# A change to a kernel

A Trainium2 kernel in raw Bass. Each change is traced through the code before it is run; then its result is given, and at the end why.

## The inputs

From the reference program:

~~~python
kernel_name = 'mk_gnn_resnorm_d4_gnn_r32_4dd994'
~~~

The reference program's inputs, by name, type and shape:

~~~text
x: float32 [3125, 64]
src: int32 [103125]
dst: int32 [103125]
edge_attr_3: float32 [103125, 3]
edge_attr_64: float32 [103125, 64]
L0_gnn_W: float32 [64, 128]
L0_gnn_attn_l: float32 [2, 64]
L0_gnn_attn_r: float32 [2, 64]
L0_gnn_bn_gamma: float32 [64]
L0_gnn_bn_beta: float32 [64]
L1_gnn_W_fc: float32 [256, 64]
L1_gnn_mu: float32 [4, 3]
L1_gnn_inv_sigma: float32 [4, 3]
L1_gnn_bias: float32 [64]
L3_gnn_W: float32 [64, 64]
L3_gnn_att_src: float32 [64]
L3_gnn_att_dst: float32 [64]
L3_gnn_bias: float32 [64]
~~~

## The kernel

This version passes the check below. Parts that the changes do not touch are left out, as marked.

~~~python
from contextlib import ExitStack
import concourse.bass as bass
from concourse import mybir
F32 = mybir.dt.float32
I32 = mybir.dt.int32
ALU = mybir.AluOpType
ACT = mybir.ActivationFunctionType
AX = mybir.AxisListType.X
N = 3125
E = 103125
D = 64
P = 128
J = 810
EP = P * J
NP = 125
NK = N // NP
G = 18
U = 5
NG = J // G
IT = NG // U
BIG = 1e37
EPS = 1e-5
SLOPE = 0.2
# ... lines 24 to 29 stand in the diff
        self.eng, self.sem, self.total, self.local, self.it, self.per = eng, sem, 0, 0, None, 0
    def link(self, ins):
        ins.then_inc(self.sem, 1)
        self.local += 1
        if self.it is None:
            self.total, self.local = self.total + 1, 0
            self.eng.wait_ge(self.sem, self.total)
        else:
            self.eng.wait_ge(self.sem, self.it * self.per + (self.total + self.local))
    def enter(self, it, per):
        self.it, self.per, self.local = it, per, 0
    def leave(self, iterations):
        assert self.local == self.per, (self.local, self.per)
        self.total += iterations * self.per
        self.it, self.local = None, 0
def gnn(nc, x, src, dst, attr3, attr64, w0, attn_l, attn_r, gamma, beta,
        w1, mu, inv_sigma, bias1, w3, att_src, att_dst, bias3, out):
    with ExitStack() as ctx:
        def sb(name, shape, dt=F32):
            return ctx.enter_context(nc.sbuf_tensor(name, shape, dt))
        def dram(name, shape, dt=F32):
            return nc.dram_tensor(name, shape, dt, kind="Internal").ap()
        def sem(name):
            return ctx.enter_context(nc.semaphore(name))
        dst_rows = dram("dst_rows", [P, J])
# ... lines 55 to 62 left out
        corr = ring_big[0:NP, 0:NK * 256]
# ... lines 64 to 76 left out
        drows = rows_big[0:NP, 0:DRING * J].rearrange("p (s c) -> p s c", s=DRING)
        ends = rows_big[0:NP, 0:NK * 256]
# ... lines 79 to 94 left out
        sel = sb("sel", [P, N])
        ident = sb("ident", [P, P])
# ... lines 97 to 101 left out
        xs = sb("xs", [NP, NK, D])
        xw = sb("xw", [NP, NK, D])
        xt = sb("xt", [NP, NK, D])
# ... lines 105 to 109 left out
        bound_i = sb("bound_i", [NP, NK], I32)
        startf = sb("startf", [NP, NK])
        nextf = sb("nextf", [NP, NK])
        has = sb("has", [NP, NK])
        norm = sb("norm", [NP, NK])
# ... lines 115 to 120 stand in the diff
        w03 = sb("w03", [D, 192])
        wst0 = sb("wst0", [P, D])
# ... lines 123 to 128 stand in the diff
        att3 = sb("att3", [D, 2])
        vecs = sb("vecs", [P, 6, D])
        feat_b = sb("feat_b", [NP, 4, D])
        mu_b = sb("mu_b", [P, 12])
        inv_b = sb("inv_b", [P, 12])
        mi_b = sb("mi_b", [P, 12])
        carry_t = sb("carry_t", [P, 4, P + 1])
        mc = sb("mc", [P, 2, P + 1])
# ... lines 137 to 139 left out
        carry = sb("carry", [P, 256])
        proj_t = sb("proj_t", [P, 2, P])
        st = sb("st", [NP, 12, NK])
        bn = sb("bn", [NP, 4, D])
        nexp_in = sb("nexp_in", [NP, 3, 2, NK])
        nexp = sb("nexp", [NP, 3, 2, NK])
        loop_logit = sb("loop_logit", [NP, NK])
        pt = [ctx.enter_context(nc.psum_tensor(f"pt{i}", [P, 512], F32)) for i in range(2)]
        pa = [ctx.enter_context(nc.psum_tensor(f"pa{i}", [P, 512], F32)) for i in range(4)]
        pb = [ctx.enter_context(nc.psum_tensor(f"pb{i}", [P, 512], F32)) for i in range(2)]
        dve_step = sem("dve_step")
        preset, dst_loaded, w_loaded, x_loaded, attr3_loaded = (sem(n) for n in (
            "preset", "dst_loaded", "w_loaded", "x_loaded", "attr3_loaded"))
        iota_done, total_ready, ident_ready = sem("iota_done"), sem("total_ready"), sem("ident_ready")
        dstf_ready, dst_stored, cross_ready = sem("dstf_ready"), sem("dst_stored"), sem("cross_ready")
        drow = [sem(f"drow{i}") for i in range(DRING)]
        drow_used, starts_ready, starts_stored, next_loaded, put_ready = (sem(n) for n in (
            "drow_used", "starts_ready", "starts_stored", "next_loaded", "put_ready"))
        zero_ready, zeroed, diag_ready, rows_bcast = (sem(n) for n in (
            "zero_ready", "zeroed", "diag_ready", "rows_bcast"))
        wt_psum, wt_copied, att_ready, vec_psum, vec_ready = (sem(n) for n in (
            "wt_psum", "wt_copied", "att_ready", "vec_psum", "vec_ready"))
        gauss_in, gauss_sq, gauss_sum, gauss_ready = (sem(n) for n in (
            "gauss_in", "gauss_sq", "gauss_sum", "gauss_ready"))
        ern_ready, ern_stored, er_first_in, er_put, er_loaded = (sem(n) for n in (
            "ern_ready", "ern_stored", "er_first_in", "er_put", "er_loaded"))
        x_ready, x_stored, sel_ready, negc_psum = (sem(n) for n in (
            "x_ready", "x_stored", "sel_ready", "negc_psum"))
        idx_loaded = [[sem(f"idx_loaded{l}_{s}") for s in range(U)] for l in range(4)]
        gathered = [[sem(f"gathered{l}_{s}") for s in range(U)] for l in range(4)]
        bond_loaded = [sem(f"bond_loaded{s}") for s in range(U)]
        slot_free = [sem(f"slot_free{l}") for l in range(4)]
        logits_ready = {l: sem(f"logits_ready{l}") for l in (0, 3)}
        w_ready = {l: sem(f"w_ready{l}") for l in (0, 3)}
        dec_ready = [sem(f"dec_ready{l}") for l in range(4)]
        scanned = [sem(f"scanned{l}") for l in range(4)]
        rows_copied = [sem(f"rows_copied{l}") for l in range(4)]
# ... lines 177 to 183 stand in the diff
        assert NG == U * IT and J == G * NG
        def wz3(k, ch=65):
            return wz[:, k, :].rearrange("p (f j) -> p f j", f=65)[:, 0:ch, :]
        def dec3(k, ch=65):
            return dec[:, k, :].rearrange("p (f j) -> p f j", f=65)[:, 0:ch, :]
        def run3(k, ch=65):
            return run[:, k, :].rearrange("p (f j) -> p f j", f=65)[:, 0:ch, :]
        def row_slot(l, r):
            w = ROWW[l]
            return rows_big[:, r * G * w:(r + 1) * G * w].rearrange("p (j c) -> p j c", c=w)
        def run_store(l, g):
# ... lines 195 to 203 stand in the diff
        CREDIT = [4, 2, 1, 2]
        ROW_USES = [(0, 3), (0, 2), (1, 3), (1, 2), (2, 3)]
        def agg_of(l):
            if l == 1:
                return ends[:, :].rearrange("p (k c) -> p k c", k=NK)
            w = 128 if l == 0 else 64
            return wz[0:NP, :, :].rearrange("p a c -> p (a c)")[:, 0:NK * w].rearrange("p (k c) -> p k c", k=NK)
        block = ctx.enter_context(nc.Block())
        @block.sync
        def _(sp):
# ... lines 214 to 219 left out
            sp.dma_start(xs[:, :, :], x.rearrange("(p k) f -> p k f", k=NK)).then_inc(x_loaded, 16)
            for t, a in ((w03[:, 0:128], w0), (w03[:, 128:192], w3),
# ... lines 222 to 235 left out
            sp.dma_start(dst_rows, dst_f[:, 1:J + 1]).then_inc(dst_stored, 16)
# ... lines 237 to 239 left out
            sp.wait_ge(cross_ready, 1)
# ... lines 241 to 267 left out
            for l in range(4):
# ... lines 269 to 277 left out
                if l < 3:
                    sp.wait_ge(x_ready, l + 1)
                    sp.dma_start(x_tab[l + 1].rearrange("(p k) f -> p k f", k=NK),
                                 (xw if l == 1 else xs)[:, :, :]).then_inc(x_stored, 16)
            sp.wait_ge(x_ready, 4)
            sp.dma_start(out.rearrange("(p k) f -> p k f", k=NK), xs[:, :, :]).then_inc(out_stored, 16)
            sp.wait_ge(out_stored, 16)
            sp.wait_ge(x_stored, 48)
            sp.wait_ge(dst_stored, 16)
# ... lines 287 to 294 left out
        def _(pool):
            nc.gpsimd.iota(nid[:, :], [[1, NK]], base=0, channel_multiplier=NK,
                           allow_small_or_imprecise_dtypes=True).then_inc(iota_done, 1)
            nc.gpsimd.iota(ident[:, :], [[1, P]], base=0, channel_multiplier=-1,
                           allow_small_or_imprecise_dtypes=True).then_inc(iota_done, 1)
# ... lines 300 to 313 stand in the diff
                for j in range(G):
                    nc.gpsimd.indirect_dma_start(
                        ring[:, s, j, 0:D], None, x_tab[l],
                        bass.IndirectOffsetOnAxis(ap=idx[:, s, j:j + 1], axis=0)).then_inc(gathered[l][s], 16)
            def scatter_er(n):
# ... lines 319 to 322 left out
                for k in range(NK):
                    nc.gpsimd.indirect_dma_start(
                        er_edges, bass.IndirectOffsetOnAxis(ap=put_i[:, k:k + 1], axis=0),
                        er_n[:, k, :], None).then_inc(er_put, 16)
                nc.gpsimd.indirect_dma_start(
                    er_first[:, :], None, er_tab,
                    bass.IndirectOffsetOnAxis(ap=dst_i[:, 1:2], axis=0)).then_inc(er_first_in, 16)
            for l in range(4):
                if l > 0:
# ... lines 332 to 339 stand in the diff
                        gather_group(l, it * 16 + 16, s)
                pool.wait_ge(row_free[l][0], 16 * (3 * IT + 1))
                pool.wait_ge(row_free[l][1], 16 * (2 * IT + 1))
# ... lines 343 to 349 stand in the diff
            nc.scalar.mul(wst0h[:, :], wst0[:, :], 0.5).then_inc(wt_copied, 1)
            act.wait_ge(wt_psum, 1)
            nc.scalar.copy(w0t[:, :], pb[0][:, 0:D]).then_inc(wt_copied, 1)
# ... lines 353 to 358 stand in the diff
            act.wait_ge(attr3_loaded, 16)
            for k in range(4):
                if k >= 2:
# ... lines 362 to 368 left out
            def decays(l, g, s):
                act.wait_ge(scanned[l], g * UNITS[l] + 1)
                if l in SOFT:
                    for h in range(UNITS[l]):
                        nc.scalar.copy(dec3(h)[:, :, 1:G + 1],
                                       wexp[:, s, 1, h:h + 1, :].broadcast_to([P, 65, G])).then_inc(dec_ready[l], 1)
                else:
                    flag = keep if l == 1 else neg
                    nc.scalar.copy(dec3(s % 2, D)[:, :, 1:G + 1],
                                   flag[:, bass.ds(g * G, G)].rearrange("p (a j) -> p a j", a=1)
                                   .broadcast_to([P, D, G])).then_inc(dec_ready[l], 1)
            def store_rows(l, g, it, s):
                before, per = ROW_USES[s]
                units, ch, stride = UNITS[l], CH[l], ROWW[l] // UNITS[l]
                slot = row_slot(l, s % 2)
                act.wait_ge(row_free[l][s % 2], it * (16 * per) + 16 * (before + 1))
                for k in range(units):
                    act.wait_ge(scanned[l], g * units + (k + 2))
# ... lines 387 to 393 left out
                act.wait_ge(rows_copied[l], g * (units * COPIES[l]) + (units * COPIES[l] + CREDIT[l]))
                act.dma_start(run_store(l, g), slot).then_inc(row_free[l][s % 2], 16)
            rounds = exps = roots = 0
            def node_exp(t, shape_in):
                act.wait_ge(exp_in, exps + 1)
                nc.scalar.activation(t, shape_in, ACT.Exp).then_inc(exp_ready, 1)
            def node_sqrt(t):
                act.wait_ge(sqrt_in, roots + 1)
                nc.scalar.activation(t, t, ACT.Sqrt).then_inc(sqrt_out, 1)
            for l in range(4):
                units = UNITS[l]
                nc.scalar.sem_inc(row_free[l][0], 16)
                nc.scalar.sem_inc(row_free[l][1], 16)
                nc.scalar.sem_inc(rows_copied[l], CREDIT[l])
                with nc.scalar.Fori(0, IT) as it:
                    for s in range(U):
                        g = it * U + s
                        if l in SOFT:
                            act.wait_ge(logits_ready[l], g + 1)
                            nc.scalar.activation(wexp[:, s, :, 0:units, :], wexp_in[:, s, :, 0:units, :],
# ... lines 414 to 416 left out
                        if l == 2:
                            act.wait_ge(gathered[2][s], it * (16 * G) + 16 * G)
                            nc.scalar.copy(wz3(s % 2, D)[:, :, 1:G + 1],
                                           ring[:, s, :, 0:D].rearrange("p j f -> p f j")).then_inc(slot_free[2], 1)
                        store_rows(l, g, it, s)
                if l in SOFT:
# ... lines 423 to 447 stand in the diff
            nc.tensor.matmul(pa[0][:, 0:256], ones[:, :], diag[:, 0:2, :].rearrange("p a b -> p (a b)"),
                             start=True, stop=True).then_inc(rows_bcast, 1)
            pe.wait_ge(w_loaded, 16 * 15)
            nc.tensor.transpose(pb[0][:, 0:D], w03[:, 0:128], ident[0:D, 0:D])
            nc.tensor.transpose(pb[0][0:D, D:2 * D], w03[:, 128:192], ident[0:D, 0:D])
# ... lines 453 to 460 stand in the diff
            for v in range(4, 6):
                last = nc.tensor.matmul(pb[1][:, v * D:(v + 1) * D], attb[0:D, v, :], w3t[:, :], start=True, stop=True)
            last.then_inc(vec_psum, 1)
            rounds = stats = 0
            for l in range(4):
                units, ch, w = UNITS[l], CH[l], ROWW[l]
                stride = w // units
                pe.wait_ge(tail_ready, l + 1)
                if l in SOFT:
                    nc.tensor.matmul(pt[0][:, 0:units * P], ones[:, :],
                                     diag[:, 0:units, :].rearrange("p a b -> p (a b)"), start=True, stop=True)
                for k in range(units):
                    last = nc.tensor.transpose(pb[0][0:ch, k * P:(k + 1) * P],
# ... lines 474 to 485 stand in the diff
                    for b in range(NK):
                        last = nc.tensor.matmul(pt[1][0:NP, b:b + 1], sel[:, b::NK], ones[:, 0:1],
                                                start=True, stop=True)
                    last.then_inc(negc_psum, 1)
                pe.wait_ge(carry_ready, l + 1)
                for b0, b1 in bank_blocks(l):
                    if rounds >= 4:
                        pe.wait_ge(corr_copied, rounds - 3)
                    for b in range(b0, b1):
                        last = nc.tensor.matmul(pa[rounds % 4][0:NP, (b - b0) * w:(b - b0 + 1) * w],
                                                sel[:, b::NK], carry[:, 0:w], start=True, stop=True)
                    last.then_inc(corr_psum, 1)
                    rounds += 1
                if not NPROJ[l]:
# ... lines 500 to 507 stand in the diff
                    if n >= 2:
# ... lines 509 to 524 stand in the diff
                        nc.tensor.matmul(pb[0][0:NP, 0:D], ones[0:NP, 0:NP], bn[:, 0, :],
                                         start=True, stop=True).then_inc(stat_sum, 1)
        @block.vector
        def _(dve):
# ... lines 529 to 534 left out
            v.memset(carry_t[:, :, 0:1], 0.0)
            v.memset(mc[:, :, 0:1], -BIG)
# ... lines 537 to 539 left out
            v.sem_inc(zero_ready, 1)
            v.sem_inc(slot_free[0], U)
# ... lines 542 to 546 left out
            v.sem_inc(dstf_ready, 1)
            first, last = dst_f[:, 1:2], dst_f[:, J:J + 1]
# ... lines 549 to 560 left out
            v.sem_inc(diag_ready, 1)
# ... lines 562 to 574 left out
            v.sem_inc(cross_ready, 1)
# ... lines 576 to 581 left out
            v.sem_inc(att_ready, 1)
            link(v.scalar_tensor_tensor(mi_b[:, :], mu_b[:, :], -1.0, inv_b[:, :], ALU.mult, ALU.mult))
            v.sem_inc(gauss_in, 1)
            link(v.tensor_scalar(sel[:, :], sel[:, :], first, fl(TAKE), ALU.is_equal, ALU.mult))
            v.sem_inc(sel_ready, 1)
# ... lines 587 to 594 left out
            v.sem_inc(ern_ready, 1)
            for k in range(NK):
                dve.wait_ge(drow[k % DRING], 16 * (k // DRING + 1))
                v.tensor_scalar(drows[:, k % DRING, :], drows[:, k % DRING, :], nid[:, k:k + 1], None,
                                ALU.is_lt, ALU.add, accum_out=below[:, k:k + 1]).then_inc(drow_used, 1)
            dve.wait_ge(drow_used, NK)
            link(v.scalar_tensor_tensor(startf[:, :], cross[:, :], float(J), below[:, :], ALU.mult, ALU.add))
            link(v.tensor_copy(start_i[:, :], startf[:, :]))
            v.sem_inc(starts_ready, 1)
            dve.wait_ge(next_loaded, 16)
            link(v.tensor_copy(nextf[:, :], next_i[:, :]))
            deg, t0, t1 = st[:, 2, :], st[:, 3, :], st[:, 4, :]
            v.tensor_scalar(t1, nextf[:, :], -1.0, 0.0, ALU.add, ALU.max)
            link(v.tensor_tensor(deg, nextf[:, :], startf[:, :], ALU.subtract))
# ... lines 609 to 614 stand in the diff
            link(v.tensor_tensor(t0, t0, t1, ALU.add))
            link(v.tensor_copy(put_i[:, :], t0))
            v.sem_inc(put_ready, 1)
            for k in range(4):
# ... lines 619 to 621 left out
                v.sem_inc(gauss_sum, 1)
            def expand_er(n, heads):
                dve.wait_ge(er_loaded, 16 * n)
                dve.wait_ge(er_first_in, 16 * n)
                for h in range(heads):
# ... lines 627 to 629 left out
                link(v.memset(mxv[:, :, 0:1], -BIG))
            def prepare(l):
# ... lines 632 to 634 left out
                for k in range(2):
                    ins = v.memset(dec3(k)[:, :, 0:1], -BIG if op_max else 0.0)
                link(ins)
                v.sem_inc(scanned[l], 1)
            def logits(l, g, it, s):
                heads = UNITS[l]
# ... lines 641 to 646 left out
                for h in range(heads):
                    ins = v.tensor_tensor(prod[:, h, :, :], ring[:, s, :, 0:D],
# ... lines 649 to 654 left out
                for h in range(heads):
                    ins = v.tensor_tensor_scan(mxv[:, h, bass.ds(g * G + 1, G)], neg[:, bass.ds(g * G, G)],
# ... lines 657 to 663 left out
                v.tensor_tensor(wexp_in[:, s, 1, 0:heads, :], wexp_in[:, s, 1, 0:heads, :], now,
                                ALU.subtract).then_inc(logits_ready[l], 1)
            def scans(l, g, s):
                units, ch = UNITS[l], CH[l]
                if l in SOFT:
                    dve.wait_ge(w_ready[l], g + 1)
                if l != 2:
                    for k in range(units):
                        weight = wexp[:, s, 0, k:k + 1, :] if l in SOFT else gauss[:, k:k + 1, bass.ds(g * G, G)]
                        ins = v.tensor_tensor(wz3(k, ch)[:, :, 1:G + 1], ring[:, s, :, 0:ch].rearrange("p j f -> p f j"),
                                              weight.broadcast_to([P, ch, G]), ALU.mult)
                    link(ins)
                    v.sem_inc(slot_free[l], 1)
                else:
                    dve.wait_ge(slot_free[2], g + (U + 1))
                def keep_last(k):
                    to = wz3((s + 1) % U % 2 if l == 2 else k, ch)
                    dve.wait_ge(scanned[l], g * units + (k + 2))
                    return v.tensor_copy(to[:, :, 0:1], run3(k % 2, ch)[:, :, G:G + 1])
                for k in range(units):
                    if l in SOFT or k == 0:
                        dve.wait_ge(dec_ready[l], g * (units if l in SOFT else 1) + ((k if l in SOFT else 0) + 1))
                    dve.wait_ge(rows_copied[l], g * (units * COPIES[l]) + (k * COPIES[l] + 1))
# ... lines 687 to 689 left out
                    v.tensor_tensor_scan(run[:, k % 2, 0:ch * (G + 1)], d, z, 0.0, *ops).then_inc(scanned[l], 1)
# ... lines 691 to 719 left out
            def carries(l):
                nonlocal n_exp
                units, ch = UNITS[l], CH[l]
                if l in SOFT:
                    for h in range(units):
                        ins = v.tensor_scalar(diag[:, h, :], ident[:, :], mxv[:, h, J:J + 1], None, ALU.mult)
                    link(ins)
                v.sem_inc(tail_ready, 1)
                dve.wait_ge(tails_t, l + 1)
                tails = pb[0]
                if l in SOFT:
                    mrow = pt[0][:, 0:units * P].rearrange("p (h b) -> p h b", h=units)
                    for h in range(units):
                        ins = v.tensor_tensor_scan(mc[:, h, 1:P + 1], negpass_b[:, :], mrow[:, h, :], -BIG,
# ... lines 734 to 736 left out
                    link(v.tensor_tensor(cexp_in[:, 0, 0:units, :], mc[:, 0:units, 0:P],
                                         negpass_b[:, :].rearrange("p (a b) -> p a b", a=1)
                                         .broadcast_to([P, units, P]), ALU.add))
                    v.tensor_tensor(cexp_in[:, 0, 0:units, :], cexp_in[:, 0, 0:units, :], mc[:, 0:units, 1:P + 1],
                                    ALU.subtract).then_inc(exp_in, 1)
                    n_exp += 1
                    dve.wait_ge(exp_ready, n_exp)
                    for h in range(units):
                        ins = v.tensor_tensor(tail_s[0:ch, h, :], tails[0:ch, h * P:(h + 1) * P], cexp[0:ch, 1, h, :],
                                              ALU.mult)
                    link(ins)
                    for h in range(units):
                        ins = v.tensor_tensor_scan(carry_t[0:ch, h, 1:P + 1], cexp[0:ch, 0, h, :], tail_s[0:ch, h, :],
                                                   0.0, ALU.mult, ALU.add)
                else:
                    for k in range(units):
                        ins = v.tensor_tensor_scan(
                            carry_t[0:ch, k, 1:P + 1], (negpass_b if l == 2 else pass_b)[0:ch, :],
                            tails[0:ch, k * P:(k + 1) * P], -BIG if l == 2 else 0.0,
# ... lines 756 to 802 stand in the diff
                n_root += 1
                dve.wait_ge(sqrt_out, n_root)
                link(v.reciprocal(t, t))
            def free_slots(l):
# ... lines 807 to 832 stand in the diff
            carries(0)
# ... lines 834 to 845 stand in the diff
            dve.wait_ge(stat_sum, 1)
            link(v.tensor_scalar(bn[:, 1, :], pb[0][0:NP, 0:D], 1.0 / N, None, ALU.mult))
            link(v.tensor_tensor(xw[:, :, :], xw[:, :, :], bf(bn[:, 1, :]), ALU.subtract))
            link(v.tensor_tensor(xt[:, :, :], xw[:, :, :], xw[:, :, :], ALU.mult))
            link(v.tensor_reduce(bn[:, 0, :], xt[:, :, :].rearrange(by_f), AX, ALU.add))
            v.sem_inc(stat_ready, 1)
            dve.wait_ge(stat_sum, 2)
            link(v.tensor_scalar(bn[:, 2, :], pb[0][0:NP, 0:D], 1.0 / N, EPS, ALU.mult, ALU.add))
            root(bn[:, 2, :])
            link(v.tensor_tensor(bn[:, 2, :], bn[:, 2, :], feat_b[:, 0, :], ALU.mult))
# ... lines 856 to 862 stand in the diff
            loop_plain(1)
            carries(1)
# ... lines 865 to 881 stand in the diff
            carries(2)
            corr2 = corr[:, 0:NK * D].rearrange("p (k f) -> p k f", k=NK)
            ends2 = ends[:, 0:NK * D].rearrange("p (k f) -> p k f", k=NK)
# ... lines 885 to 897 stand in the diff
            node_dot(st[:, 2, :], vecs[0:NP, 4, :])
            link(v.tensor_tensor(st[:, 2, :], st[:, 2, :], er_n[:, :, 0], ALU.add))
            link(v.scalar_tensor_tensor(loop_logit[:, :], st[:, 2, :], SLOPE, st[:, 2, :], ALU.mult, ALU.max))
            expand_er(2, 1)
# ... lines 902 to 915 stand in the diff
        "L3_gnn_W", "L3_gnn_att_src", "L3_gnn_att_dst", "L3_gnn_bias"]
def kernel(**inputs):
    import numpy as _np
# ... lines 919 to 922 left out
    for name in _INS:
        a = _np.ascontiguousarray(inputs[name])
        if a.shape[0] == E:
            padded = _np.full((EP,) + a.shape[1:], N if name == "dst" else 0, a.dtype)
# ... lines 927 to 929 left out
        args.append(nc.dram_tensor(f"in_{name}", a.shape, mybir.dt.from_np(a.dtype), kind="ExternalInput").ap())
# ... lines 931 to 933 left out
~~~

## The check

Each version is built for the chip and then run in the instruction-level simulator with its race detector on. The run must end, and the outputs must be finite and agree with the reference within bounds. A version can fail by a data race, a semaphore race, a deadlock, NaN or inf, wrong values, a read of memory that it has not written, or a refusal by the build. The simulator fills memory that was never written with NaN and refuses most reads of bytes that still belong to an earlier tile.

## Change 1, to the kernel above

~~~diff
--- before.py
+++ after.py
@@ -24,6 +24,7 @@
 ROWW = [132, 256, 64, 66]
 UNITS = [2, 4, 1, 1]
 CH = [65, 64, 64, 65]
+CHUNKS = [(0, 8), (8, 16), (16, 21), (21, 25)]
 DRING = 5
 class Step:
     def __init__(self, eng, sem):
@@ -115,6 +116,8 @@
         end_i = sb("end_i", [NP, NK], I32)
         put_i = sb("put_i", [NP, NK], I32)
         negc = sb("negc", [NP, NK])
+        nege = sb("nege", [NP, NK])
+        small = sb("small", [NP, 3, 2, NK])
         er_n = sb("er_n", [NP, NK, 2])
         er_first = sb("er_first", [P, 2])
         total_i = sb("total_i", [1, 1], I32)
@@ -123,6 +126,7 @@
         wst0h = sb("wst0h", [P, D])
         w1a = sb("w1a", [D, 4 * D])
         wst1 = sb("wst1", [P, 2, D])
+        w1t = sb("w1t", [D, 4, D])
         w0t = sb("w0t", [P, D])
         w3t = sb("w3t", [D, D])
         att0 = sb("att0", [P, 2])
@@ -177,7 +181,9 @@
         row_free = [[sem(f"row_free{l}_{r}") for r in range(2)] for l in range(4)]
         tail_ready, tails_t, exp_in, exp_ready, carry_scanned, carry_back, carry_ready = (sem(n) for n in (
             "tail_ready", "tails_t", "exp_in", "exp_ready", "carry_scanned", "carry_back", "carry_ready"))
-        corr_psum, corr_copied, ends_in = sem("corr_psum"), sem("corr_copied"), sem("ends_in")
+        corr_psum, corr_copied = sem("corr_psum"), sem("corr_copied")
+        ends_in = [[sem(f"ends_in{l}_{c}") for c in range(len(CHUNKS))] for l in range(4)]
+        proj_read = sem("proj_read")
         agg_ready, agg_t, agg_tc, proj_done, stat_ready, stat_sum, sqrt_in, sqrt_out = (sem(n) for n in (
             "agg_ready", "agg_t", "agg_tc", "proj_done", "stat_ready", "stat_sum", "sqrt_in", "sqrt_out"))
         out_stored = sem("out_stored")
@@ -195,9 +201,12 @@
             return run_tab[l].rearrange("(p j) c -> p j c", j=J)[:, bass.ds(g * G, G), :]
         def bank_blocks(l):
             per = min(512 // ROWW[l], NK)
-            return [(b, min(b + per, NK)) for b in range(0, NK, per)]
+            return [] if l == 1 else [(b, min(b + per, NK)) for b in range(0, NK, per)]
+        def chunk_of(k):
+            return next(c for c, (b0, b1) in enumerate(CHUNKS) if b0 <= k < b1)
         ROUNDS = [sum(len(bank_blocks(m)) for m in range(l)) for l in range(5)]
         NPROJ = [1, 2, 0, 1]
+        PROJ_READS = [0, len(CHUNKS), 2 * len(CHUNKS), 2 * len(CHUNKS)]
         PIECE0 = [0, NK, 3 * NK, 3 * NK, 4 * NK]
         SOFT = (0, 3)
         COPIES = [2, 1, 1, 2]
@@ -300,14 +309,15 @@
             nc.gpsimd.iota(total_i[:, :], [[1, 1]], base=E, channel_multiplier=0).then_inc(total_ready, 1)
             nc.gpsimd.iota(sel[:, :], [[1, N]], base=0, channel_multiplier=0,
                            allow_small_or_imprecise_dtypes=True).then_inc(iota_done, 1)
-            pool.wait_ge(dst_stored, 16)
-            pool.wait_ge(cross_ready, 1)
-            for k in range(NK):
-                if k >= DRING:
-                    pool.wait_ge(drow_used, k - DRING + 1)
-                nc.gpsimd.indirect_dma_start(
-                    drows[:, k % DRING, :], None, dst_rows,
-                    bass.IndirectOffsetOnAxis(ap=bound_i[:, k:k + 1], axis=0)).then_inc(drow[k % DRING], 16)
+            def fetch_dst_rows():
+                pool.wait_ge(dst_stored, 16)
+                pool.wait_ge(cross_ready, 1)
+                for k in range(NK):
+                    if k >= DRING:
+                        pool.wait_ge(drow_used, k - DRING + 1)
+                    nc.gpsimd.indirect_dma_start(
+                        drows[:, k % DRING, :], None, dst_rows,
+                        bass.IndirectOffsetOnAxis(ap=bound_i[:, k:k + 1], axis=0)).then_inc(drow[k % DRING], 16)
             def gather_group(l, loads, s):
                 pool.wait_ge(idx_loaded[l][s], loads)
                 nc.gpsimd.nop(nofuse=True)
@@ -332,8 +342,11 @@
                     pool.wait_ge(x_stored, 16 * l)
                 if l in SOFT:
                     gather_group(l, 16, 0)
+                    if l == 0:
+                        fetch_dst_rows()
+                        gather_group(l, 16, 1)
                     scatter_er(1 if l == 0 else 2)
-                    for s in range(1, U):
+                    for s in range(2 if l == 0 else 1, U):
                         gather_group(l, 16, s)
                 with nc.gpsimd.Fori(1 if l in SOFT else 0, IT) as it:
                     for s in range(U):
@@ -343,7 +356,7 @@
                 for k in range(NK):
                     nc.gpsimd.indirect_dma_start(
                         ends[:, k * ROWW[l]:(k + 1) * ROWW[l]], None, run_tab[l],
-                        bass.IndirectOffsetOnAxis(ap=end_i[:, k:k + 1], axis=0)).then_inc(ends_in, 16)
+                        bass.IndirectOffsetOnAxis(ap=end_i[:, k:k + 1], axis=0)).then_inc(ends_in[l][chunk_of(k)], 16)
         @block.scalar
         def _(act):
             act.wait_ge(w_loaded, 16 * 15)
@@ -353,6 +366,7 @@
             nc.scalar.copy(w3t[:, :], pb[0][0:D, D:2 * D]).then_inc(wt_copied, 1)
             nc.scalar.copy(wst1[:, :, :], pb[0][:, 2 * D:4 * D].rearrange("p (a o) -> p a o", a=2)
                            ).then_inc(wt_copied, 1)
+            nc.scalar.copy(w1t[:, :, :], pb[0][0:D, 4 * D:8 * D].rearrange("p (k o) -> p k o", k=4)).then_inc(wt_copied, 1)
             act.wait_ge(vec_psum, 1)
             nc.scalar.copy(vecs[:, :, :], pb[1][:, 0:6 * D].rearrange("p (v f) -> p v f", v=6)).then_inc(vec_ready, 1)
             act.wait_ge(gauss_in, 1)
@@ -423,25 +437,31 @@
                     node_exp(cexp[:, :, 0:units, :], cexp_in[:, :, 0:units, :])
                     exps += 1
                 act.wait_ge(carry_back, l + 1)
-                nc.scalar.copy(carry[:, 0:ROWW[l]], pb[1][:, 0:ROWW[l]]).then_inc(carry_ready, 1)
+                width = D if l == 1 else ROWW[l]
+                nc.scalar.copy(carry[:, 0:width], pb[1][:, 0:width]).then_inc(carry_ready, 1)
                 for b0, b1 in bank_blocks(l):
                     act.wait_ge(corr_psum, rounds + 1)
                     nc.scalar.copy(corr[:, b0 * ROWW[l]:b1 * ROWW[l]],
                                    pa[rounds % 4][0:NP, 0:(b1 - b0) * ROWW[l]]).then_inc(corr_copied, 1)
                     rounds += 1
-                if l in SOFT:
-                    parts = 2 if l == 0 else 3
-                    node_exp(nexp[:, 0:parts, 0:units, :], nexp_in[:, 0:parts, 0:units, :])
-                    exps += 1
                 width = 64 if l == 3 else 128
-                for n in range(PIECE0[l], PIECE0[l + 1]):
-                    act.wait_ge(agg_t, n + 1)
-                    if n >= 2:
-                        act.wait_ge(proj_done, n - 1)
-                    nc.scalar.copy(proj_t[0:width, n % 2, 0:NP], pt[n % 2][0:width, 0:NP]).then_inc(agg_tc, 1)
-                for t in ([norm[:, :], bn[:, 2, :]] if l == 0 else []) + [st[:, 1, :]]:
-                    node_sqrt(t)
-                    roots += 1
+                for b0, b1 in CHUNKS:
+                    if l in SOFT:
+                        parts = 2 if l == 0 else 3
+                        node_exp(nexp[:, 0:parts, 0:units, b0:b1], nexp_in[:, 0:parts, 0:units, b0:b1])
+                        exps += 1
+                    for n in range(PIECE0[l] + b0 * NPROJ[l], PIECE0[l] + b1 * NPROJ[l]):
+                        act.wait_ge(agg_t, n + 1)
+                        if n >= 2:
+                            act.wait_ge(proj_done, n - 1)
+                        nc.scalar.copy(proj_t[0:width, n % 2, 0:NP], pt[n % 2][0:width, 0:NP]).then_inc(agg_tc, 1)
+                    if l > 0:
+                        node_sqrt(st[:, 1, b0:b1])
+                        roots += 1
+                if l == 0:
+                    for t in (norm[:, :], bn[:, 2, :], st[:, 1, :]):
+                        node_sqrt(t)
+                        roots += 1
         @block.tensor
         def _(pe):
             pe.wait_ge(diag_ready, 1)
@@ -453,8 +473,10 @@
             for a in range(2):
                 last = nc.tensor.transpose(pb[0][:, (2 + a) * D:(3 + a) * D], w1a[:, a * 128:(a + 1) * 128],
                                            ident[0:D, 0:D])
+            for k in range(4):
+                last = nc.tensor.transpose(pb[0][0:D, (4 + k) * D:(5 + k) * D], w1a[:, k * D:(k + 1) * D], ident[0:D, 0:D])
             last.then_inc(wt_psum, 1)
-            pe.wait_ge(wt_copied, 4)
+            pe.wait_ge(wt_copied, 5)
             pe.wait_ge(att_ready, 1)
             for v in range(4):
                 nc.tensor.matmul(pb[1][:, v * D:(v + 1) * D], attb[:, v, :], w0t[:, :], start=True, stop=True)
@@ -474,12 +496,17 @@
                                                wz3(k, ch)[:, :, 0:1].rearrange("p f a -> p (f a)"), ident[:, :])
                 last.then_inc(tails_t, 1)
                 pe.wait_ge(carry_scanned, l + 1)
-                for k in range(units):
-                    last = nc.tensor.transpose(pb[1][:, k * stride:k * stride + ch], carry_t[0:ch, k, 0:P],
-                                               ident[0:ch, 0:ch])
-                    if l in SOFT:
-                        last = nc.tensor.transpose(pb[1][:, k * stride + 65:k * stride + 66], mc[0:1, k, 0:P],
-                                                   ident[0:1, 0:1])
+                if l == 1:
+                    for k in range(4):
+                        last = nc.tensor.matmul(pb[1][:, 0:D], carry_t[0:D, k, 0:P], w1t[:, k, :],
+                                                start=(k == 0), stop=(k == 3))
+                else:
+                    for k in range(units):
+                        last = nc.tensor.transpose(pb[1][:, k * stride:k * stride + ch], carry_t[0:ch, k, 0:P],
+                                                   ident[0:ch, 0:ch])
+                        if l in SOFT:
+                            last = nc.tensor.transpose(pb[1][:, k * stride + 65:k * stride + 66], mc[0:1, k, 0:P],
+                                                       ident[0:1, 0:1])
                 last.then_inc(carry_back, 1)
                 if l == 0:
                     pe.wait_ge(sel_ready, 1)
@@ -500,8 +527,15 @@
                     continue
                 width = 64 if l == 3 else 128
                 agg = agg_of(l)
-                pe.wait_ge(agg_ready, l + 1 if l < 3 else 3)
+                if l > 0:
+                    pe.wait_ge(proj_read, PROJ_READS[l])
                 pe.wait_ge(corr_copied, ROUNDS[l + 1])
+                def arrived(c):
+                    if l == 1:
+                        b0, b1 = CHUNKS[c]
+                        pe.wait_ge(ends_in[1][c], 16 * (b1 - b0))
+                    else:
+                        pe.wait_ge(agg_ready, (0 if l == 0 else len(CHUNKS)) + c + 1)
                 def turn(n):
                     m = n - PIECE0[l]
                     b, c = m // NPROJ[l], m % NPROJ[l]
@@ -509,16 +543,23 @@
                         pe.wait_ge(agg_tc, n - 1)
                     nc.tensor.transpose(pt[n % 2][0:width, 0:NP], agg[:, b, c * 128:c * 128 + width],
                                         ident[0:NP, 0:NP]).then_inc(agg_t, 1)
-                turn(PIECE0[l])
-                for n in range(PIECE0[l], PIECE0[l + 1]):
-                    if n + 1 < PIECE0[l + 1]:
-                        turn(n + 1)
-                    m = n - PIECE0[l]
-                    b, c = m // NPROJ[l], m % NPROJ[l]
-                    rhs = wst0h[:, :] if l == 0 else wst1[:, c, :] if l == 1 else w03[:, 128:192]
-                    pe.wait_ge(agg_tc, n + 1)
-                    nc.tensor.matmul(pa[b // 8][0:NP, (b % 8) * D:(b % 8 + 1) * D], proj_t[0:width, n % 2, 0:NP],
-                                     rhs, start=(c == 0), stop=(c == NPROJ[l] - 1)).then_inc(proj_done, 1)
+                for chunk, (b0, b1) in enumerate(CHUNKS):
+                    n0, n1 = PIECE0[l] + b0 * NPROJ[l], PIECE0[l] + b1 * NPROJ[l]
+                    arrived(chunk)
+                    turn(n0)
+                    for n in range(n0, n1):
+                        if n + 1 < n1:
+                            turn(n + 1)
+                        m = n - PIECE0[l]
+                        b, c = m // NPROJ[l], m % NPROJ[l]
+                        rhs = wst0h[:, :] if l == 0 else wst1[:, c, :] if l == 1 else w03[:, 128:192]
+                        product = pa[chunk][0:NP, (b - b0) * D:(b - b0 + 1) * D]
+                        pe.wait_ge(agg_tc, n + 1)
+                        last = nc.tensor.matmul(product, proj_t[0:width, n % 2, 0:NP], rhs, start=(c == 0),
+                                                stop=(c == NPROJ[l] - 1 and l != 1))
+                        if l == 1 and c == 1:
+                            last = nc.tensor.matmul(product, sel[:, b::NK], carry[:, 0:D], start=False, stop=True)
+                        last.then_inc(proj_done, 1)
                 if l == 0:
                     for r in range(2):
                         pe.wait_ge(stat_ready, r + 1)
@@ -609,6 +650,7 @@
             v.tensor_copy(end_i[:, :], t1)
             v.tensor_scalar(norm[:, :], deg, 1.0, None, ALU.max)
             link(v.tensor_scalar(has[:, :], deg, 1.0, None, ALU.min))
+            link(v.tensor_scalar(nege[:, :], has[:, :], -1.0, BIG, ALU.add, ALU.mult))
             link(v.tensor_scalar(t0, nid[:, :], float(EP), None, ALU.add))
             link(v.tensor_tensor(t1, startf[:, :], t0, ALU.subtract))
             link(v.tensor_tensor(t1, t1, has[:, :], ALU.mult))
@@ -756,47 +798,63 @@
                             *((ALU.add, ALU.max) if l == 2 else (ALU.mult, ALU.add)))
                 ins.then_inc(carry_scanned, 1)
             def bk(ap, n):
-                return ap.rearrange("p (k a) -> p k a", a=1).broadcast_to([NP, NK, n])
-            def bf(ap):
-                return ap.rearrange("p (a f) -> p a f", a=1).broadcast_to([NP, NK, D])
-            def merge_soft(l):
+                return ap.rearrange("p (k a) -> p k a", a=1).broadcast_to([NP, ap.shape[1], n])
+            def bf(ap, n=NK):
+                return ap.rearrange("p (a f) -> p a f", a=1).broadcast_to([NP, n, D])
+            def merge_soft(l, b0, b1):
                 nonlocal n_exp
-                heads = UNITS[l]
-                e4 = ends[:, 0:NK * ROWW[l]].rearrange("p (k h c) -> p k h c", k=NK, h=heads)
-                c4 = corr[:, 0:NK * ROWW[l]].rearrange("p (k h c) -> p k h c", k=NK, h=heads)
-                agg = agg_of(l)
-                for h in range(heads):
-                    m_ends, m_corr, m_all = st[:, 9, :], st[:, 5 + h, :], st[:, 7 + h, :]
-                    link(v.tensor_tensor(m_corr, c4[:, :, h, 65], negc[:, :], ALU.add))
-                    if l == 3:
-                        link(v.tensor_scalar(m_ends, has[:, :], -1.0, BIG, ALU.add, ALU.mult))
-                        link(v.tensor_tensor(m_ends, m_ends, e4[:, :, h, 65], ALU.add))
-                        link(v.tensor_tensor(m_all, m_ends, loop_logit[:, :], ALU.max))
-                        link(v.tensor_tensor(m_all, m_all, m_corr, ALU.max))
-                        v.tensor_tensor(nexp_in[:, 2, h, :], loop_logit[:, :], m_all, ALU.subtract)
-                    else:
-                        m_ends = e4[:, :, h, 65]
-                        link(v.tensor_tensor(m_all, m_ends, m_corr, ALU.max))
-                    v.tensor_tensor(nexp_in[:, 0, h, :], m_ends, m_all, ALU.subtract)
-                    link(v.tensor_tensor(nexp_in[:, 1, h, :], m_corr, m_all, ALU.subtract))
+                heads, nk = UNITS[l], b1 - b0
+                e4 = ends[:, b0 * ROWW[l]:b1 * ROWW[l]].rearrange("p (k h c) -> p k h c", k=nk, h=heads)
+                c4 = corr[:, b0 * ROWW[l]:b1 * ROWW[l]].rearrange("p (k h c) -> p k h c", k=nk, h=heads)
+                agg = agg_of(l)[:, b0:b1, :]
+                x0, x1, x2 = (nexp_in[:, i, :, b0:b1] for i in range(3))
+                f0, f1, f2 = (nexp[:, i, :, b0:b1] for i in range(3))
+                m_all, den = small[:, 0, :, b0:b1], small[:, 1, :, b0:b1]
+                m_ends = e4[:, :, :, 65].rearrange("p k h -> p h k")
+                m_corr = c4[:, :, :, 65].rearrange("p k h -> p h k")
+                d_ends = e4[:, :, :, 64].rearrange("p k h -> p h k")
+                d_corr = c4[:, :, :, 64].rearrange("p k h -> p h k")
+                def both(ap):
+                    return ap[:, b0:b1].rearrange("p (a k) -> p a k", a=1).broadcast_to([NP, heads, nk])
+                s0, s1 = x0[:, 0:heads, :], x1[:, 0:heads, :]
+                m_all, den = m_all[:, 0:heads, :], den[:, 0:heads, :]
+                link(v.tensor_tensor(s0, m_ends, both(nege), ALU.add))
+                link(v.tensor_tensor(s1, m_corr, both(negc), ALU.add))
+                link(v.tensor_tensor(m_all, s0, s1, ALU.max))
+                if l == 3:
+                    link(v.tensor_tensor(m_all, m_all, both(loop_logit), ALU.max))
+                    v.tensor_tensor(x2[:, 0:heads, :], both(loop_logit), m_all, ALU.subtract)
+                v.tensor_tensor(s0, s0, m_all, ALU.subtract)
+                link(v.tensor_tensor(s1, s1, m_all, ALU.subtract))
                 v.sem_inc(exp_in, 1)
                 n_exp += 1
                 dve.wait_ge(exp_ready, n_exp)
+                s0, s1, s2 = f0[:, 0:heads, :], f1[:, 0:heads, :], f2[:, 0:heads, :]
+                tmp = small[:, 2, 0:heads, b0:b1]
+                v.tensor_tensor(den, d_ends, s0, ALU.mult)
+                link(v.tensor_tensor(tmp, d_corr, s1, ALU.mult))
+                link(v.tensor_tensor(den, den, tmp, ALU.add))
+                if l == 3:
+                    link(v.tensor_tensor(den, den, s2, ALU.add))
+                link(v.tensor_scalar(den, den, 1e-16 if l == 3 else 0.0, 1e-30, ALU.add, ALU.max))
+                link(v.reciprocal(den, den))
+                if l == 0:
+                    link(v.tensor_tensor(den, den, both(has), ALU.mult))
+                else:
+                    v.tensor_tensor(s2, s2, den, ALU.mult)
+                v.tensor_tensor(s0, s0, den, ALU.mult)
+                link(v.tensor_tensor(s1, s1, den, ALU.mult))
                 for h in range(heads):
-                    v.tensor_tensor(e4[:, :, h, 0:65], e4[:, :, h, 0:65], bk(nexp[:, 0, h, :], 65), ALU.mult)
-                    link(v.tensor_tensor(c4[:, :, h, 0:65], c4[:, :, h, 0:65], bk(nexp[:, 1, h, :], 65), ALU.mult))
-                for h in range(heads):
-                    link(v.tensor_tensor(e4[:, :, h, 0:65], e4[:, :, h, 0:65], c4[:, :, h, 0:65], ALU.add))
+                    to = agg[:, :, h * D:(h + 1) * D]
+                    v.tensor_tensor(to, e4[:, :, h, 0:D], bk(f0[:, h, :], D), ALU.mult)
+                    link(v.tensor_tensor(c4[:, :, h, 0:D], c4[:, :, h, 0:D], bk(f1[:, h, :], D), ALU.mult))
+                    ins = v.tensor_tensor(to, to, c4[:, :, h, 0:D], ALU.add)
                     if l == 3:
-                        link(v.tensor_tensor(xt[:, :, :], xs[:, :, :], bk(nexp[:, 2, h, :], D), ALU.mult))
-                        v.tensor_tensor(e4[:, :, h, 0:D], e4[:, :, h, 0:D], xt[:, :, :], ALU.add)
-                        link(v.tensor_tensor(e4[:, :, h, 64], e4[:, :, h, 64], nexp[:, 2, h, :], ALU.add))
-                    link(v.tensor_scalar(st[:, 9, :], e4[:, :, h, 64], 1e-16 if l == 3 else 0.0, 1e-30,
-                                         ALU.add, ALU.max))
-                    link(v.reciprocal(st[:, 9, :], st[:, 9, :]))
-                    if l == 0:
-                        link(v.tensor_tensor(st[:, 9, :], st[:, 9, :], has[:, :], ALU.mult))
-                    link(v.tensor_tensor(agg[:, :, h * D:(h + 1) * D], e4[:, :, h, 0:D], bk(st[:, 9, :], D), ALU.mult))
+                        link(ins)
+                        link(v.tensor_tensor(xt[:, b0:b1, :], xs[:, b0:b1, :], bk(f2[:, h, :], D), ALU.mult))
+                        ins = v.tensor_tensor(to, to, xt[:, b0:b1, :], ALU.add)
+                link(ins)
+                v.sem_inc(agg_ready, 1)
             def root(t):
                 nonlocal n_root
                 v.sem_inc(sqrt_in, 1)
@@ -807,26 +865,31 @@
                 if l == 3:
                     link(v.memset(ring[:, :, :, D:D + 1], 1.0))
                 v.sem_inc(slot_free[l], U)
-            def projected(l):
-                dve.wait_ge(proj_done, PIECE0[l + 1])
-                for b in range(0, NK, 8):
-                    n = min(8, NK - b)
-                    p = pa[b // 8][0:NP, 0:n * D].rearrange("p (k f) -> p k f", f=D)
-                    if l == 0:
-                        ins = v.tensor_copy(xw[:, b:b + n, :], p)
-                    else:
-                        ins = v.tensor_tensor(xw[:, b:b + n, :], xw[:, b:b + n, :], p, ALU.add)
+            def projected(l, b0, b1):
+                dve.wait_ge(proj_done, PIECE0[l] + b1 * NPROJ[l])
+                p = pa[chunk_of(b0)][0:NP, 0:(b1 - b0) * D].rearrange("p (k f) -> p k f", f=D)
+                w = xw[:, b0:b1, :]
+                if l == 0:
+                    ins = v.tensor_copy(w, p)
+                elif l == 1:
+                    ins = v.tensor_tensor(xt[:, b0:b1, :], p, bk(has[:, b0:b1], D), ALU.mult)
+                else:
+                    ins = v.tensor_tensor(w, w, p, ALU.add)
                 link(ins)
-            def layer_norm():
-                mean, var = st[:, 0, :], st[:, 1, :]
-                link(v.tensor_reduce(mean, xw[:, :, :], AX, ALU.add))
+                v.sem_inc(proj_read, 1)
+                if l == 1:
+                    link(v.tensor_tensor(w, w, xt[:, b0:b1, :], ALU.add))
+            def layer_norm(b0, b1):
+                mean, var = st[:, 0, b0:b1], st[:, 1, b0:b1]
+                w, t = xw[:, b0:b1, :], xt[:, b0:b1, :]
+                link(v.tensor_reduce(mean, w, AX, ALU.add))
                 link(v.tensor_scalar(mean, mean, 1.0 / D, None, ALU.mult))
-                link(v.tensor_tensor(xw[:, :, :], xw[:, :, :], bk(mean, D), ALU.subtract))
-                link(v.tensor_tensor(xt[:, :, :], xw[:, :, :], xw[:, :, :], ALU.mult))
-                link(v.tensor_reduce(var, xt[:, :, :], AX, ALU.add))
+                link(v.tensor_tensor(w, w, bk(mean, D), ALU.subtract))
+                link(v.tensor_tensor(t, w, w, ALU.mult))
+                link(v.tensor_reduce(var, t, AX, ALU.add))
                 link(v.tensor_scalar(var, var, 1.0 / D, EPS, ALU.mult, ALU.add))
                 root(var)
-                link(v.tensor_tensor(xs[:, :, :], xw[:, :, :], bk(var, D), ALU.mult))
+                link(v.tensor_tensor(xs[:, b0:b1, :], w, bk(var, D), ALU.mult))
             expand_er(1, 2)
             prepare(0)
             loop_soft(0)
@@ -834,12 +897,14 @@
             dve.wait_ge(negc_psum, 1)
             link(v.tensor_scalar(negc[:, :], pt[1][0:NP, 0:NK], -1.0, BIG, ALU.add, ALU.mult))
             dve.wait_ge(corr_copied, ROUNDS[1])
-            dve.wait_ge(ends_in, 16 * NK)
-            merge_soft(0)
-            v.sem_inc(agg_ready, 1)
+            for c, (b0, b1) in enumerate(CHUNKS):
+                dve.wait_ge(ends_in[0][c], 16 * (b1 - b0))
+                merge_soft(0, b0, b1)
+                if c:
+                    projected(0, *CHUNKS[c - 1])
             free_slots(1)
+            projected(0, *CHUNKS[-1])
             root(norm[:, :])
-            projected(0)
             by_f = "p k f -> p f k"
             link(v.tensor_reduce(bn[:, 0, :], xw[:, :, :].rearrange(by_f), AX, ALU.add))
             v.sem_inc(stat_ready, 1)
@@ -856,7 +921,7 @@
             link(v.tensor_tensor(xw[:, :, :], xw[:, :, :], bf(bn[:, 2, :]), ALU.mult))
             link(v.tensor_tensor(xw[:, :, :], xw[:, :, :], bf(feat_b[:, 1, :]), ALU.add))
             link(v.scalar_tensor_tensor(xw[:, :, :], xw[:, :, :], 0.0, xs[:, :, :], ALU.max, ALU.add))
-            layer_norm()
+            layer_norm(0, NK)
             v.sem_inc(x_ready, 1)
             prepare(1)
             dve.wait_ge(gauss_ready, 1)
@@ -865,17 +930,11 @@
             dve.wait_ge(x_stored, 16)
             link(v.tensor_scalar(xw[:, :, :], xs[:, :, :], 2.0, None, ALU.mult))
             link(v.tensor_tensor(xw[:, :, :], xw[:, :, :], bf(feat_b[:, 2, :]), ALU.add))
-            dve.wait_ge(corr_copied, ROUNDS[2])
-            dve.wait_ge(ends_in, 32 * NK)
-            agg1 = agg_of(1)
-            corr1 = corr[:, :].rearrange("p (k c) -> p k c", k=NK)
-            link(v.tensor_tensor(agg1, agg1, corr1, ALU.add))
-            link(v.tensor_tensor(agg1, agg1, bk(has[:, :], 256), ALU.mult))
-            v.sem_inc(agg_ready, 1)
             free_slots(2)
-            projected(1)
-            layer_norm()
-            link(v.tensor_tensor(xw[:, :, :], xs[:, :, :], bk(norm[:, :], D), ALU.mult))
+            for b0, b1 in CHUNKS:
+                projected(1, b0, b1)
+                layer_norm(b0, b1)
+                link(v.tensor_tensor(xw[:, b0:b1, :], xs[:, b0:b1, :], bk(norm[:, b0:b1], D), ALU.mult))
             v.sem_inc(x_ready, 1)
             prepare(2)
             loop_plain(2)
@@ -885,13 +944,15 @@
             dve.wait_ge(corr_copied, ROUNDS[3])
             link(v.tensor_tensor(corr2, corr2, bk(negc[:, :], D), ALU.add))
             link(v.tensor_tensor(st[:, 10, :], norm[:, :], has[:, :], ALU.mult))
-            dve.wait_ge(ends_in, 48 * NK)
-            link(v.tensor_tensor(corr2, corr2, ends2, ALU.max))
             dve.wait_ge(x_stored, 32)
-            link(v.tensor_tensor(xw[:, :, :], corr2, bk(st[:, 10, :], D), ALU.mult))
+            for c, (b0, b1) in enumerate(CHUNKS):
+                dve.wait_ge(ends_in[2][c], 16 * (b1 - b0))
+                w = xw[:, b0:b1, :]
+                link(v.tensor_tensor(w, corr2[:, b0:b1, :], ends2[:, b0:b1, :], ALU.max))
+                link(v.tensor_tensor(w, w, bk(st[:, 10, b0:b1], D), ALU.mult))
+                link(v.tensor_tensor(w, w, xs[:, b0:b1, :], ALU.add))
+                layer_norm(b0, b1)
             free_slots(3)
-            link(v.tensor_tensor(xw[:, :, :], xw[:, :, :], xs[:, :, :], ALU.add))
-            layer_norm()
             v.sem_inc(x_ready, 1)
             node_dot(er_n[:, :, 0], vecs[0:NP, 5, :])
             v.sem_inc(ern_ready, 1)
@@ -902,14 +963,14 @@
             prepare(3)
             loop_soft(3)
             carries(3)
-            dve.wait_ge(corr_copied, ROUNDS[4])
-            dve.wait_ge(ends_in, 64 * NK)
-            merge_soft(3)
-            v.sem_inc(agg_ready, 1)
             dve.wait_ge(x_stored, 48)
             link(v.tensor_tensor(xw[:, :, :], xs[:, :, :], bf(feat_b[:, 3, :]), ALU.add))
-            projected(3)
-            layer_norm()
+            dve.wait_ge(corr_copied, ROUNDS[4])
+            for c, (b0, b1) in enumerate(CHUNKS):
+                dve.wait_ge(ends_in[3][c], 16 * (b1 - b0))
+                merge_soft(3, b0, b1)
+                projected(3, b0, b1)
+                layer_norm(b0, b1)
             v.sem_inc(x_ready, 1)
 _INS = ["x", "src", "dst", "edge_attr_3", "edge_attr_64", "L0_gnn_W", "L0_gnn_attn_l", "L0_gnn_attn_r",
         "L0_gnn_bn_gamma", "L0_gnn_bn_beta", "L1_gnn_W_fc", "L1_gnn_mu", "L1_gnn_inv_sigma", "L1_gnn_bias",
~~~

### Trace

1. The diff in order.
- `CHUNKS` splits 25 node columns into 8, 8, 5, 4. New SBUF: `nege`, `small`, `w1t`.
- `ends_in` becomes 4x4 semaphores; `proj_read` is new. `bank_blocks(1)` becomes empty; `PROJ_READS` is [0,4,8,8].
- Pool: the `drows` fetch moves behind the layer-0 slot-0 gather; the slot-1 gather moves before `scatter_er`. End gathers signal per chunk.
- ACT: a fifth `wt_copied` copy from `pb[0]`; a narrower `carry` for layer 1; exp, piece copies and sqrt go per chunk.
- PE: four transposes into `pb[0]`; layer 1 projects its carry into `pb[1]`; products go into `pa[chunk]`; new waits.
- DVE: `nege`, a rewritten `merge_soft`, chunked `projected` and `layer_norm`, moved `free_slots`.

2. Weights. `pb[0][0:D, (4 + k) * D:(5 + k) * D]` covers columns 256 to 511, which ends exactly at the 2 KiB bank. Each input `w1a[:, k*D:(k+1)*D]` is 64x64. `last.then_inc(wt_psum, 1)` now follows the final transpose, and PE matmuls complete in order. ACT increments `wt_copied` for wst0h, w0t, w3t, wst1, w1t: five, matching `pe.wait_ge(wt_copied, 5)`.

3. Layer-1 carry. `carry_t[0:D, k, 0:P]` gives K=64, M=128; `w1t[:, k, :]` is K=64, N=64. Four matmuls accumulate with start only at k=0, and nothing else enters `pb[1]` between them. `w1t[:, k]` holds the input channels k*64 onward, the same order in which `wst1` cuts 128-row halves. So carry @ W replaces the 256-wide carry, and `sel` @ that equals the old corr @ W. The mask by `has` moves after the product, which is linear. The algebra agrees.

4. Do several products in one `pa` bank clear each other? The Trainium skill states that a first matmul clears the written-bits of the whole bank in its quadrants. For b=0 the order is n=25 (start), n=26 (no start), the `sel` matmul (stop); only then does n=27 start at column 64. Transposes in `turn` go to `pt`. Each group is finished before the next start, and cleared bits leave data intact. Eight products of 64 fill 512 columns. No sum is lost.

5. Counts. One `proj_done` per n, also in layer 1, where the c=1 increment sits on the `sel` matmul. `PIECE0` = [0,25,75,75,100]. `projected(1, 0, 8)` waits 25+16=41; the last waits 75. Layer 3 waits 83, 91, 96, 100. `agg_ready` rises only in `merge_soft`: 1..4 in layer 0, 5..8 in layer 3; `arrived` asks c+1 and 4+c+1. `ends_in` asks 128, 128, 80, 64, matching one 16 per column. `ROUNDS` becomes [0,9,9,13,17], and the running `rounds` on PE and ACT use the same empty list.

6. Does the chunk order cycle? Layer 0: DVE merge 0 waits for exp 0; ACT then copies pieces 0..7, which need PE, which needs `agg_ready` 1. DVE merge 1 waits for exp 1, which ACT reaches after pieces 0..7; those need only `agg_t` and `proj_done` from PE. `projected(0, chunk 0)` follows. At the tail, the last `projected` precedes `root(norm)`, and ACT takes its three roots after its chunks. Layer 1: pieces, then sqrt, per chunk on ACT; projected, then `layer_norm`, on DVE. Layer 2 has empty piece ranges and four roots on both sides. Layer 3: exp, pieces, sqrt against merge, projected, `layer_norm`. All the orders match.

7. The removed layer-1 `agg_ready` wait protected PE. `pa` could still be read by DVE from layer 0: `pe.wait_ge(proj_read, 4)` closes it. `ends` is now read by PE straight from DMA: `ends_in[1][c]` at its full count. `carry`: `pe.wait_ge(carry_ready, l + 1)`. `pt[1]` at n=25: `agg_tc` 24.
Next overwrite of `ends` (it aliases `rows_big`): ACT writes row slots for layer 2 only after waiting `agg_t` for n=74, so the transposes are done. Layer 2 overwrites `carry` after `carry_back` 3, issued behind the `sel` matmuls on PE.

8. PSUM collisions. DVE reads `pa[c-1]` while PE writes `pa[c]`: different banks. Layer-2 corr rounds start in `pa[1]` after `tail_ready` 3, which DVE raises after all of `projected(1)`. `negc` in `pt[1]` is read by DVE before the first `agg_ready`, hence before `turn(1)`. These are ordered.

9. `merge_soft`. For h=0 in layer 0 the final add is not linked, but h=1 touches other columns, and `link(ins)` closes the last; DVE is a strict FIFO. `den` and `tmp` are both written before `link` on `tmp`. `f2` is read only where l == 3, and ACT writes parts 0..2 there. `nege` for an empty node is -1e37; sums reach about -1e37, inside fp32, and the clamped `den` times `has` yields zero. For has=1 `nege` is 0. The self-loop weight enters `den` and the numerator once each. `xs[:, b0:b1, :]` is read before `layer_norm` of the same chunk overwrites it, and `x_stored` 48 is waited for earlier.

10. Aliasing of ring and `corr`. `free_slots(3)`, which memsets ring column 64, now follows the whole layer-2 loop reading `corr2`. `free_slots(1)` follows all merges. `free_slots(2)` comes early, but layer 1 no longer writes `corr`. Good. In layer 2 `xw` is written after `x_stored` 32.

11. Pool reorder. `gather_group(0, 16, 0)` now blocks on `idx_loaded[0][0]` before the `drows` fetch, and `gather_group(l, 16, 1)` precedes `scatter_er`. Could SP hold those loads back until `starts_ready` or `er_put`? That would be a cycle: starts need `drow`, which needs Pool. SP's load lines are left out, so this stays undecided. Before the change, slot 0 was already gathered ahead of `scatter_er`, so its load did not depend on `er_put`. `drows` in `rows_big` is still finished by DVE before any layer-0 scan, so the row stores do not meet it. Ring aliases besides `corr` are also left out.

12. Legality and space. `projected` has one PSUM input per instruction. Operand starts are partition 0, and the visible views have at most three free dims. SBUF grows 100+600+1024 bytes; the total cannot be formed. Visible semaphores come to about 152, under the 256 on the core, of which some are reserved.

13. Weighing. No printed line yields a fault. The riskiest new access is PE reading `ends` directly, closed by `pe.wait_ge(ends_in[1][c], 16 * (b1 - b0))` and by ACT's `agg_t` waits before reuse. The remaining doubt is the Pool order against SP's unprinted loads, which would be a hang. The forecast is a pass.

Verdict before the run: it passes the check (chance of passing: 70 in 100).

### Result

The version passed the check.

## Why change 1 passed

A near version failed with a data race:

~~~text
PsumBankConflict: PSUM bank conflict (core 0): PE WRITE(pa1) and the earlier DVE READ(pa1) both use PSUM bank 3, partitions 0-31, and nothing orders them: the earlier instruction is DVE instruction #914 and engine PE is only synchronized with DVE instructions through #912.
Prior Instruction I-5459 : DVE TensorCopy out=[dt.float32@xw_set+512:[[1600, 125], [1, 320]]] in=[dt.float32@pa1_set:[[512, 125], [1, 320]]]  update:S[dve_step]++1
[cut]
~~~

From that version to this one:

~~~diff
--- before.py
+++ after.py
@@ -25,5 +25,5 @@
 UNITS = [2, 4, 1, 1]
 CH = [65, 64, 64, 65]
-CHUNKS = [(0, 13), (13, 20), (20, 25)]
+CHUNKS = [(0, 8), (8, 16), (16, 21), (21, 25)]
 DRING = 5
 class Step:
@@ -554,5 +554,5 @@
                         b, c = m // NPROJ[l], m % NPROJ[l]
                         rhs = wst0h[:, :] if l == 0 else wst1[:, c, :] if l == 1 else w03[:, 128:192]
-                        product = pa[b // 8][0:NP, (b % 8) * D:(b % 8 + 1) * D]
+                        product = pa[chunk][0:NP, (b - b0) * D:(b - b0 + 1) * D]
                         pe.wait_ge(agg_tc, n + 1)
                         last = nc.tensor.matmul(product, proj_t[0:width, n % 2, 0:NP], rhs, start=(c == 0),
@@ -868,17 +868,16 @@
             def projected(l, b0, b1):
                 dve.wait_ge(proj_done, PIECE0[l] + b1 * NPROJ[l])
-                for b in range(b0 - b0 % 8, b1, 8):
-                    lo, hi = max(b, b0), min(b + 8, b1)
-                    p = pa[b // 8][0:NP, (lo - b) * D:(hi - b) * D].rearrange("p (k f) -> p k f", f=D)
-                    if l == 0:
-                        ins = v.tensor_copy(xw[:, lo:hi, :], p)
-                    elif l == 1:
-                        ins = v.tensor_tensor(xt[:, lo:hi, :], p, bk(has[:, lo:hi], D), ALU.mult)
-                    else:
-                        ins = v.tensor_tensor(xw[:, lo:hi, :], xw[:, lo:hi, :], p, ALU.add)
+                p = pa[chunk_of(b0)][0:NP, 0:(b1 - b0) * D].rearrange("p (k f) -> p k f", f=D)
+                w = xw[:, b0:b1, :]
+                if l == 0:
+                    ins = v.tensor_copy(w, p)
+                elif l == 1:
+                    ins = v.tensor_tensor(xt[:, b0:b1, :], p, bk(has[:, b0:b1], D), ALU.mult)
+                else:
+                    ins = v.tensor_tensor(w, w, p, ALU.add)
                 link(ins)
                 v.sem_inc(proj_read, 1)
                 if l == 1:
-                    link(v.tensor_tensor(xw[:, b0:b1, :], xw[:, b0:b1, :], xt[:, b0:b1, :], ALU.add))
+                    link(v.tensor_tensor(w, w, xt[:, b0:b1, :], ALU.add))
             def layer_norm(b0, b1):
                 mean, var = st[:, 0, b0:b1], st[:, 1, b0:b1]
~~~

The easiest place to break is layer 0's overlap. DVE runs `merge_soft` for chunk 1, which raises `agg_ready` to 2, and only then `projected(0, *CHUNKS[c - 1])`. PE passes `arrived(1)` at 2, so it multiplies chunk 1 while DVE may still read chunk 0. No semaphore orders these two; separate banks make an order unnecessary. `product = pa[chunk][0:NP, ...]` gives each chunk its own 2 KiB tensor, at most 8 x 64 = 512 columns, and `projected` reads only `pa[chunk_of(b0)]`. Between layers, `pe.wait_ge(tail_ready, l + 1)` already holds the next write to those banks until the earlier `projected` reads are done; `pe.wait_ge(proj_read, PROJ_READS[l])` comes later in the PE loop and adds no order.

The near version had `(0, 13), (13, 20)` with `pa[b // 8]`. Columns 8 to 12 of chunk 0 and 13 to 15 of chunk 1 then shared pa1. The message's DVE TensorCopy fits: `xw_set+512` is column 8 x 64, and 320 elements are five columns. PE's write to pa1, likely column 13's product at offset 320, touches other bytes of the same bank. The message says PE is synchronized with DVE only through #912, while the read is #914.

The deciding rule, from the PSUM page and the message, is that ordering is needed per bank and quadrant, not per address. The page gives `PSUM_COLLISION` for such a pair on trn2; the near version's chip run is not run.

The trace in hindsight. One reason proves false, in step 7, without changing the verdict. Step 8 decided it: "DVE reads `pa[c-1]` while PE writes `pa[c]`: different banks", which is exactly what the near version lacked. It did not spell out that `agg_ready` 2 comes before DVE's chunk-0 read, so nothing but the bank split separates the pair. Step 7 said that DVE could still read `pa` from layer 0 and that `proj_read` 4 closes this. `pe.wait_ge(tail_ready, l + 1)` had closed it already, since `carries(1)` raises `tail_ready` to 2 only after every layer-0 `projected`.

Recounted and right: `ROUNDS` [0,9,9,13,17], waits of 41 and 75, layer 3's 83, 91, 96, 100, and 152 semaphores. Step 11 rested on SP's left-out load lines; the pass settles that the moved gathers do not deadlock. Step 12's space total could not be formed; the build accepted it.

To carry over. When a change lets PE project one chunk while DVE still reads the previous one, map each chunk's columns to PSUM banks: a chunk boundary inside a bank needs a wait even though the columns are disjoint.
